# A change to a kernel

A Trainium2 kernel in raw Bass. Each change is traced through the code before it is run; then its result is given, and at the end why.

## The inputs

From the reference program:

~~~python
kernel_name = 'mk_prb_d1_jaxref_r8_94a32c'
~~~

The reference program's inputs, by name, type and shape:

~~~text
L0_attn_x: float32 [4, 1024, 128]
L0_attn_Wq: float32 [128, 128]
L0_attn_Wk: float32 [128, 64]
L0_attn_Wv: float32 [128, 64]
L0_attn_memory: float32 [64, 64]
L0_attn_memory_norm: float32 [64]
L0_attn_memory_weight: float32 [1]
L0_ffn_gw1: float32 [32, 128]
L0_ffn_gb1: float32 [32]
L0_ffn_gw2: float32 [8, 32]
L0_ffn_gb2: float32 [8]
L0_ffn_qWm: float32 [128, 128]
L0_ffn_qU: float32 [8, 128, 16]
L0_ffn_qS: float32 [8, 16]
L0_ffn_qV: float32 [8, 16, 128]
L0_ffn_qb: float32 [128]
L0_ffn_kWm: float32 [128, 128]
L0_ffn_kU: float32 [8, 128, 16]
L0_ffn_kS: float32 [8, 16]
L0_ffn_kV: float32 [8, 16, 128]
L0_ffn_kb: float32 [128]
L0_ffn_vWm: float32 [128, 128]
L0_ffn_vU: float32 [8, 128, 16]
L0_ffn_vS: float32 [8, 16]
L0_ffn_vV: float32 [8, 16, 128]
L0_ffn_vb: float32 [128]
L0_ffn_oWm: float32 [128, 128]
L0_ffn_oU: float32 [8, 128, 16]
L0_ffn_oS: float32 [8, 16]
L0_ffn_oV: float32 [8, 16, 128]
L0_ffn_ob: float32 [128]
~~~

## The kernel

This version passes the check below. Parts that the changes do not touch are left out, as marked.

~~~python
import concourse.bass as bass
from concourse import mybir
from contextlib import ExitStack
FP32 = mybir.dt.float32
BF16 = mybir.dt.bfloat16
ALU = mybir.AluOpType
ACT = mybir.ActivationFunctionType
AX = mybir.AxisListType
def attention_mix_kernel(nc, x, w_attn, w_main, u_t, v_er, s_er, b_qkv, b_o, g_w1, g_b1, g_w2, g_b2,
                         mem_aug, mem_w, ident_in, before_in, out):
    B, S, D = x.shape
    E = g_w2.shape[1]
    GH = g_w1.shape[1]
    HD = 8
    NH = D // HD
    T = S // 128
    J = 4
    HG = NH // J
    RG = 2 * HG
    RU = 2 * RG
    NG = B * RG
    NU = 2 * NG
    HQ = S // 2
    ST = HQ // 128
    GC = J * HD
    MW = D // 2 + 1
    SCALE = float(HD) ** -0.5
    EPS = 1e-5
    PARTS = 3
# ... lines 30 to 35 stand in the diff
    SHIFTS = 8
    JOB = 16 * PARTS
    q_parts = nc.dram_tensor("q_parts", (NG, J, PARTS, HD, S), BF16, kind="Internal").ap()
    k_parts = nc.dram_tensor("k_parts", (NG, J, PARTS, HD, S), BF16, kind="Internal").ap()
    ctx = ExitStack()
    with ctx:
        def sb(name, shape, dt=FP32):
            return ctx.enter_context(nc.sbuf_tensor(name, shape, dt))
        def sem(name):
            return ctx.enter_context(nc.semaphore(name))
# ... lines 46 to 59 left out
        ident = sb("ident", [128, 128])
        before = sb("before", [1, E, E])
# ... lines 62 to 90 left out
        mem_inv = sb("mem_inv", [128, 2, ST, 2])
        v_all = sb("v_all", [128, 2 * RG, T, J, HD])
        v_now = sb("v_now", [128, 2, T, J, 32])
        exp_q = sb("exp_q", [128, 2, 2, S], BF16)
        exp_k = sb("exp_k", [128, 2, 2, S], BF16)
# ... lines 96 to 106 stand in the diff
        mixed = sb("mixed", [128, T, D])
        psum = ctx.enter_context(nc.psum_tensor("psum", [128, 8 * 512], FP32))
        def bank(n, k=1):
            return psum[:, n * 512:(n + k) * 512]
        def slot(n):
            return bank(3 + 2 * (n % 2), 2)
        pv_bank = bank(7)
# ... lines 114 to 156 left out
        shift_loaded = sem("shift_loaded")
        v_staged = sem("v_staged")
        scores_ready = sem("scores_ready")
        exp_done = sem("exp_done")
        pv_done = sem("pv_done")
        pv_evac = sem("pv_evac")
        ring_full = sem("ring_full")
        ring_free = sem("ring_free")
        maxima_turned = sem("maxima_turned")
# ... lines 166 to 173 stand in the diff
        moe_ready = sem("moe_ready")
        mix_ready = sem("mix_ready")
        x_mixed = sem("x_mixed")
        out_summed = sem("out_summed")
        out_stored = sem("out_stored")
        last_stored = sem("last_stored")
        ACT_TAKES = 14
        GATE_STEPS = 12
        TAKE = {"x": 1, "q": 3, "k": 5, "v": 7}
        def take(name, part):
# ... lines 184 to 192 stand in the diff
            return 0 <= s < LAST
        def has_pv(s):
            return 0 <= s - 1 < LAST
        def turns_heads(u):
# ... lines 197 to 211 stand in the diff
        D_ROW = {3: ("out", 0), 4: ("hidden", 0), 5: ("logits", 0), 7: ("gates", 0), 8: ("weights", 0),
                 10: ("memory", 0), 11: ("memory", 1)}
        OF_OUTPUT = ("turn", "out", "share", "gather", "mix", "store")
# ... lines 215 to 217 left out
        def placed(table, u):
            if 0 <= u < NU and u % RU in table:
                name, part = table[u % RU]
                r = row_of(name, u // RU)
# ... lines 222 to 227 stand in the diff
                  (5, 7): [[("gate", 2)], [("gate", 3)]], (6, 0): [[("gate", 4)], [("gate", 5)]],
                  (6, 1): [[("gate", 6)], [("gate", 7)]], (6, 2): [[("gate", 8)], [("gate", 9)]],
                  (6, 4): [[("gate", 10)], [("gate", 11)]], (6, 5): [[("gate", 12)], [("gate", 13)]],
                  (7, 1): [[("elu", 0)], []], (7, 4): [[("elu", 1)], []],
                  (7, 7): [[("ug", 0), ("ug", 1)], [("ug", 2), ("ug", 3)]]}
        SCALAR = {(6, 0): [("gate exp", 0)], (6, 1): [("neg", 0)], (6, 2): [("neg", 1)], (6, 3): [("tanh", 0)],
                  (6, 4): [("tanh", 1)], (6, 6): [("exp", 0)], (6, 7): [("exp", 1)]}
        POOL = {(0, 5): [("gather", 0)], (1, 7): [("mix", 0)], (4, 0): [("store", 0)], (5, 7): [("split", 0)],
                (7, 7): [("split", 1)], (12, 0): [("memory", 0)], (12, 3): [("split", 2)], (13, 7): [("split", 3)]}
        T_FIRST = {-13: [("hidden", 0, bank(7))], -12: [("logits", 0, bank(7))], -10: [("memory", 0, bank(0, 2))],
                   -8: [("memory", 1, bank(0, 2))], -5: [("gates", 0, bank(2))], -3: [("weights", 0, bank(7))],
                   -2: [("q", 2, bank(0)), ("q", 3, bank(1))],
                   -1: [("k", 2, bank(2)), ("k", 3, bank(7)), ("v", 2, bank(0)), ("v", 3, bank(1))]}
        V_FIRST = {-13: [[("hidden", 0)], []], -12: [[("logits", 0)], [("gate", 2)]],
                   -11: [[("gate", 3)], [("gate", 4)]], -10: [[("memory", 0), ("gate", 5)], [("gate", 6)]],
                   -9: [[("gate", 7)], [("gate", 8)]], -8: [[("memory", 1), ("gate", 9)], [("gate", 10)]],
                   -7: [[("gate", 11)], [("gate", 12)]], -6: [[("gate", 13)], []], -5: [[("gates", 0)], []],
                   -4: [[("ug", 0), ("ug", 1), ("ug", 2), ("ug", 3)], []], -3: [[("weights", 0)], []]}
        def load_rows(eng, dst, at0, parts, runs, done):
            for block, count, part in runs:
                at = at0 + HD * block
                eng.dma_start(dst[at:at + HD * count, :, :],
                              parts[HD * part:HD * (part + count)]).then_inc(done, 16)
        def load_exp(eng, dst, slot_no, parts, group, runs):
            for h in range(2):
                rows = parts[group].rearrange("(p h) c d s -> h (c d) p s", h=2)[h]
                load_rows(eng, dst[:, slot_no, :, :], 64 * h, rows, runs, exp_loaded)
# ... lines 255 to 261 left out
        def store_parts(eng, k, b, done):
            for c, part in enumerate((part_hi[:, k, :], part_mid[:, k % 2, :], part_lo[:, k % 2, :])):
                dst, at = ((q_parts, c), (k_parts, PARTS - 1 - c))[k % 2]
                first = b * RG + (k // 2) * HG
                eng.dma_start(dst[first:first + HG, :, at, :, :].rearrange("g j d s -> (g j) d s"),
# ... lines 267 to 273 left out
        def _(sp):
# ... lines 275 to 284 left out
            load_exp(sp, exp_q, 0, q_parts, 0, Q_RUNS)
            load_exp(sp, exp_k, 0, k_parts, 0, K_RUNS)
            load_max(sp, 1)
# ... lines 288 to 300 stand in the diff
                    sp.wait_ge(scores_ready, J * 2 * T * g + 1)
                    load_exp(sp, exp_q, (g + 1) % 2, q_parts, g + 1, Q_RUNS)
                    load_exp(sp, exp_k, (g + 1) % 2, k_parts, g + 1, K_RUNS)
# ... lines 304 to 312 left out
            for h in range(2):
                sp.wait_ge(out_summed, B + h)
                sp.dma_start(out[B - 1, h * HQ:(h + 1) * HQ].rearrange("(t p) d -> p t d", p=128),
                             mixed[:, h * ST:(h + 1) * ST, :]).then_inc(last_stored, 16)
            sp.wait_ge(last_stored, 32)
            sp.wait_ge(out_stored, 16 * (B - 1))
        @block.gpsimd
        def _(pool):
# ... lines 321 to 329 left out
            for h in range(2):
                pool.memset(exp_k[64 * h + 32:64 * h + 64, :, :, :].bitcast(FP32), TWO_ONES).then_inc(exp_init, 1)
# ... lines 332 to 334 left out
            pool.memset(v_now[:, :, :, :, HD:HD + 1], 1.0).then_inc(init_done, 1)
            pool.wait_ge(init_done, 2)
            def stage_v(g):
# ... lines 338 to 341 left out
                pool.tensor_copy(v_now[:, g % 2, :, :, 0:HD], v_all[:, g % (2 * RG), :, :, :]).then_inc(v_staged, 1)
            def split(k, b):
# ... lines 344 to 355 left out
                pool.tensor_tensor(part_mid[:, k % 2, :], full[:, k, :], part_hi[:, k, :],
                                   ALU.subtract).then_inc(split_step, 1)
                pool.wait_ge(split_step, n + 2)
                pool.tensor_tensor(part_lo[:, k % 2, :], rest[:, :], part_mid[:, k % 2, :],
                                   ALU.subtract).then_inc(split_step, 1)
                pool.wait_ge(split_step, n + 3)
                store_parts(pool, k, b, q_or_k)
            def add_memory(b):
# ... lines 364 to 366 left out
                pool.tensor_tensor(am, am, ob_row[:, :].unsqueeze(1).to_broadcast([128, T, D]),
# ... lines 368 to 371 left out
            def gather(o, groups):
                for hg in groups:
                    pool.wait_ge(heads_taken, o * RU + RU // 2 + 2 * hg + 2)
                    pool.wait_ge(elu_ready, min(o + 2, B))
                    done = pool.tensor_copy(
                        ctx_b[:, :, hg * GC:(hg + 1) * GC].rearrange("p (h t) c -> p h t c", h=2),
                        ctx_all[:, (o % 2) * RU + RU // 2 + 2 * hg:(o % 2) * RU + RU // 2 + 2 * hg + 2, :, :])
                    if hg == groups[-1]:
                        done.then_inc(ctx_gathered, 1)
            def mix(o):
                pool.wait_ge(mix_ready, o + 1)
                pool.wait_ge(x_step, o * 2 + 2)
                pool.tensor_tensor(mixed[:, :, :], mixed[:, :, :], x_all[:, o * T:(o + 1) * T, :],
                                   ALU.add).then_inc(x_mixed, 1)
# ... lines 386 to 399 stand in the diff
                    r = row_of(name, b)
                    if r is None:
                        continue
                    if name == "gather":
                        gather(r, range(HG))
                    elif name == "mix":
                        mix(r)
                    elif name == "store":
                        store_out(r)
                    elif name == "split":
                        split(part, r)
                    elif name == "memory":
# ... lines 412 to 417 stand in the diff
            act.dma_start(w_a[:, :, :], w_attn).then_inc(w_first, 16)
            for dst, src in WEIGHTS:
                act.dma_start(dst, src).then_inc(w_loaded, 16)
            act.wait_ge(w_loaded, 16 * len(WEIGHTS))
            nc.scalar.activation(mw[:, 1:2], mw[:, 0:1], ACT.Exp, scale=-1.0).then_inc(gate_exp, 1)
            def empty(name, part, b, src):
                n = take(name, part)
                half = slice((part % 2) * HQ, (part % 2 + 1) * HQ)
                branch = part // 2
                if n == 3 and b > 0:
                    act.wait_ge(q_stored, b * (2 * JOB) - JOB)
                    act.wait_ge(k_stored, b * (2 * JOB) - JOB)
                    act.wait_ge(elu_ready, b)
                act.wait_ge(to_act, b * ACT_TAKES + n)
                if name == "x":
                    nc.scalar.activation(xnt[:, half], src, ACT.Identity,
                                         accum_out=pooled[:, part:part + 1]).then_inc(act_took, 1)
                elif name == "v":
                    tiles = slice((part % 2) * ST, (part % 2 + 1) * ST)
                    first = (b % 2) * RG + branch * HG
                    heads = v_all[:, first:first + HG, tiles, :, :].rearrange("p g t j d -> p t g (j d)")
                    nc.scalar.activation(heads, src.rearrange("p (t g c) -> p t g c", t=ST, g=HG),
                                         ACT.Identity).then_inc(act_took, 1)
                else:
                    k = 2 * branch + (name == "k")
                    off = bias[:, k % 2:k % 2 + 1] if branch else 0.0
                    nc.scalar.activation(full[:, k, half], src, ACT.Identity, bias=off).then_inc(act_took, 1)
            def round_hi(name, part):
                k = int(name == "k")
                half = slice(part * HQ, (part + 1) * HQ)
                act.wait_ge(act_took, take(name, part))
                done = nc.scalar.activation(part_hi[:, k, half], full[:, k, half], ACT.Identity)
                if part:
                    done.then_inc(hi_ready, 1)
            def prepare(name, part, b):
                half = slice(part * HQ, (part + 1) * HQ)
                if name == "gate exp":
                    act.wait_ge(gate_step, b * GATE_STEPS + 2)
                    nc.scalar.activation(gate_e[:, :], logits[:, :], ACT.Exp,
                                         bias=gate_s[:, 0:1]).then_inc(gate_exp, 1)
                elif name == "neg":
                    act.wait_ge(act_took, b * ACT_TAKES + take("q", 1))
                    nc.scalar.activation(elu_a[:, half], full[:, 0, half], ACT.Relu, scale=-1.0).then_inc(neg_ready, 1)
                elif name == "tanh":
                    act.wait_ge(neg_ready, b * 2 + (part + 1))
                    nc.scalar.activation(elu_t[:, half], elu_a[:, half], ACT.Tanh, scale=-0.5)
                elif name == "exp":
                    if b > 0:
                        act.wait_ge(x_step, b * 2)
                    nc.scalar.activation(elu_e[:, half], elu_a[:, half], ACT.Exp, scale=-1.0).then_inc(tanh_ready, 1)
            def empty_turned(h, o, src):
# ... lines 469 to 474 stand in the diff
            for n, name in enumerate(("x", "q", "k")):
                for h in range(2):
                    empty(name, h, 0, bank(2 + 2 * n + h))
                    if n:
                        round_hi(name, h)
            for name in ("neg", "tanh", "exp"):
                for h in range(2):
                    prepare(name, h, 0)
            for h in range(2):
                empty("v", h, 0, bank(h))
            for s in range(FIRST, 0):
                if s == -11:
                    prepare("gate exp", 0, 0)
# ... lines 488 to 513 stand in the diff
            first = (o % 2) * RU + RU // 2 + 2 * hg
            nc.scalar.activation(ctx_b[:, :, hg * GC:(hg + 1) * GC].rearrange("p (h t) c -> p h t c", h=2),
                                 ctx_all[:, first:first + 2, :, :], ACT.Identity).then_inc(ctx_gathered, 1)
            for h in range(2):
                empty_turned(h, o, bank(h))
        @block.tensor
        def _(pe):
            def taken(name, part, b):
                if name in TAKE:
                    pe.wait_ge(act_took, b * ACT_TAKES + take(name, part))
                elif name == "turn":
                    pe.wait_ge(ct_evac, b * 2 + part + 1)
                elif name == "hidden":
                    pe.wait_ge(hidden_ready, b + 1)
                elif name == "logits":
                    pe.wait_ge(gate_step, b * GATE_STEPS + 1)
                elif name == "gates":
                    pe.wait_ge(scale_taken, b + 1)
                elif name == "memory":
                    pe.wait_ge(memory_taken, b * 2 + part + 1)
                elif name == "weights":
                    pe.wait_ge(weights_ready, b + 1)
                elif name == "out":
                    pe.wait_ge(out_summed, b + 1)
            def prepare(name, part, b, dst):
                h, branch = part % 2, part // 2
                if name == "x":
                    pe.wait_ge(xn_ready, b * 2 + (h + 1))
                    for t in range(ST):
                        last = nc.tensor.transpose(dst[:, t * 128:(t + 1) * 128], xn[:, h * ST + t, :], ident[:, :])
                    last.then_inc(to_act, 1)
                elif name in ("q", "k"):
# ... lines 546 to 549 left out
                    nc.tensor.matmul(dst, w, xnt[:, h * HQ:(h + 1) * HQ], start=True, stop=True).then_inc(to_act, 1)
                elif name == "v":
                    w = (w_now if branch else w_a)[:, 2, :]
                    for t in range(ST):
                        rows = slice((h * ST + t) * 128, (h * ST + t + 1) * 128)
                        last = nc.tensor.matmul(dst[:, t * D:(t + 1) * D], xnt[:, rows], w, start=True, stop=True)
                    last.then_inc(to_act, 1)
                elif name == "hidden":
# ... lines 558 to 561 left out
                    for half in range(2):
                        last = nc.tensor.matmul(dst[0:GH, 0:1], gw1[:, :], pooled[:, half:half + 1],
                                                start=(half == 0), stop=(half == 1))
                    last.then_inc(hidden_full, 1)
# ... lines 566 to 569 left out
                elif name == "gates":
                    pe.wait_ge(gates_ready, b + 1)
                    nc.tensor.matmul(dst[:, 192:193], gate_rep[:, :, :].rearrange("b e r -> b (e r)"),
                                     ident[0:1, 0:1], start=True, stop=True).then_inc(gates_full, 1)
                elif name == "memory":
# ... lines 575 to 577 left out
                    for t in range(ST):
                        rows = slice((part * ST + t) * 128, (part * ST + t + 1) * 128)
                        last = nc.tensor.matmul(dst[:, 256 * t:256 * t + 2 * MW], elu_a[:, rows], mem_sb[:, :],
                                                start=True, stop=True)
                    last.then_inc(memory_full, 1)
                elif name == "weights":
                    pe.wait_ge(ug_ready, b + 1)
                    for w in range(4):
                        last = nc.tensor.matmul(dst[:, w * D:(w + 1) * D], v_sb[:, w, :], ug[:, w, :],
                                                start=True, stop=True)
                    last.then_inc(weights_full, 1)
                elif name == "turn":
                    pe.wait_ge(ctx_gathered, b + 1 + (b == B - 1))
                    for t in range(ST):
                        last = nc.tensor.transpose(dst[:, t * 128:(t + 1) * 128], ctx_b[:, h * ST + t, :],
                                                   ident[:, :])
                    last.then_inc(ct_ready, 1)
            def out_half(h, o, dst):
                pe.wait_ge(ct_evac, o * 2 + (h + 1))
                for t in range(ST):
                    rows = slice((h * ST + t) * 128, (h * ST + t + 1) * 128)
# ... lines 599 to 625 stand in the diff
                                          max_k[64 * c:64 * c + KR, mg % 2, 2 * p + h, :], start=True, stop=True)
                mm.then_inc(ring_full, 1)
# ... lines 628 to 646 stand in the diff
                u, t = q // T, q % T
                pe.wait_ge(exp_done, J * (q + 1))
                if t == 0:
                    if u >= 1:
                        pe.wait_ge(pv_evac, u)
                    if u % 2 == 0:
                        pe.wait_ge(v_staged, u // 2 + 1)
                for j in range(J):
# ... lines 655 to 672 stand in the diff
                for h in range(2):
                    prepare(name, h, 0, bank((2 + 2 * n + h) % 8))
            pe.wait_ge(act_took, 8)
            for s in range(FIRST, END):
                u, kt = s // T, s % T
                if s < 0:
                    for name, part, dst in T_FIRST.get(s, ()):
# ... lines 680 to 685 stand in the diff
                        elif (name, part) == ("k", 3):
                            taken("weights", 0, 0)
                        elif name == "v":
                            taken("q", part, 0)
                        prepare(name, part, 0, dst)
                if s == 0:
# ... lines 692 to 703 stand in the diff
                    scores(s, 2)
                if has_pv(s):
# ... lines 706 to 722 stand in the diff
                out_half(h, B - 1, bank(5 + h)).then_inc(moe_ready, 1)
        @block.vector
        def _(dve):
            def variance(part, k):
                for t in range(part.start, part.stop):
                    last = nc.vector.bn_stats(bn_st[:, t, :], x_all[:, t, :])
                last.then_inc(ln_step, 1)
                dve.wait_ge(ln_step, 5 * k + 1)
                for t in range(part.start, part.stop):
                    last = nc.vector.bn_aggr(bn_mv[:, t, :], bn_st[:, t, :])
                last.then_inc(ln_step, 1)
                dve.wait_ge(ln_step, 5 * k + 2)
                nc.vector.tensor_scalar(rstd[:, 1, part], bn_mv[:, part, 1], EPS, None, ALU.add).then_inc(pow_in, 1)
            def inverse_root(part, k):
                first, var, tmp = (rstd[:, i, part] for i in range(3))
                dve.wait_ge(pow_out, k + 1)
                nc.vector.tensor_tensor(tmp, first, first, ALU.mult).then_inc(ln_step, 1)
                dve.wait_ge(ln_step, 5 * k + 3)
                nc.vector.tensor_tensor(tmp, tmp, var, ALU.mult).then_inc(ln_step, 1)
                dve.wait_ge(ln_step, 5 * k + 4)
                nc.vector.tensor_scalar(tmp, tmp, -0.5, 1.5, ALU.mult, ALU.add).then_inc(ln_step, 1)
                dve.wait_ge(ln_step, 5 * k + 5)
                nc.vector.tensor_tensor(first, first, tmp, ALU.mult).then_inc(ln_done, 1)
                dve.wait_ge(ln_done, k + 1)
            def normalise(j, b):
                for t in (2 * j, 2 * j + 1):
                    at = b * T + t
                    last = nc.vector.tensor_scalar(xn[:, t, :], x_all[:, at, :], bn_mv[:, at, 0:1],
                                                   rstd[:, 0, at:at + 1], ALU.subtract, ALU.mult)
                if j % 2:
                    last.then_inc(xn_ready, 1)
# ... lines 754 to 759 left out
            for k in range(2):
# ... lines 761 to 763 left out
                nc.vector.tensor_tensor(first_rest, full[:, k, :], part_hi[:, k, :],
                                        ALU.subtract).then_inc(first_step, 1)
# ... lines 766 to 768 left out
                nc.vector.tensor_tensor(part_lo[:, k, :], first_rest, part_mid[:, k, :],
                                        ALU.subtract).then_inc(first_split, 1)
# ... lines 771 to 773 left out
            nc.vector.tensor_scalar(gw1[:, :], gw1[:, :], 1.0 / S, None, ALU.mult).then_inc(w_scaled, 1)
# ... lines 775 to 777 left out
            nc.vector.reciprocal(mw[:, 2:3], mw[:, 1:2]).then_inc(w_scaled, 1)
            dve.wait_ge(w_scaled, 3)
            nc.vector.tensor_scalar(mw[:, 3:4], mw[:, 2:3], -1.0, 1.0, ALU.mult, ALU.add).then_inc(w_scaled, 1)
            dve.wait_ge(w_scaled, 4)
            weighted = mem_sb[:, :].rearrange("p (a c) -> p a c", a=2)[:, :, 0:MW - 1]
            nc.vector.tensor_scalar(weighted, weighted, mw[:, 2:3], None, ALU.mult).then_inc(w_scaled, 1)
# ... lines 784 to 819 left out
            def prepare(name, part, b, src=None):
# ... lines 821 to 832 left out
                elif name == "gates":
                    dve.wait_ge(gates_full, b + 1)
                    nc.vector.tensor_scalar(gs[:, :], s_sb[:, :], src[:, 192:193], None,
                                            ALU.mult).then_inc(scale_taken, 1)
                elif name == "ug":
                    if part == 0:
                        dve.wait_ge(scale_taken, b + 1)
                    last = nc.vector.tensor_scalar(ug[:, part, :], u_sb[:, part, :], gs[:, part:part + 1], None,
                                                   ALU.mult)
                    if part == 3:
                        last.then_inc(ug_ready, 1)
                elif name == "elu" and part == 0:
                    dve.wait_ge(tanh_ready, b * 2 + 2)
                    nc.vector.scalar_tensor_tensor(elu_t[:, :], elu_e[:, :], 1.0, elu_t[:, :], ALU.add,
                                                   ALU.mult).then_inc(elu_step, 1)
# ... lines 848 to 851 left out
                elif name == "memory":
                    num = src.rearrange("p (t n) -> p t n", t=ST)[:, :, 0:2 * MW].rearrange(
                        "p t (a c) -> p t a c", a=2)
                    dve.wait_ge(memory_full, b * 2 + (part + 1))
                    nc.vector.reciprocal(mem_inv[:, part, :, :], num[:, :, :, MW - 1]).then_inc(memory_inv, 1)
                    dve.wait_ge(memory_inv, b * 2 + (part + 1))
                    nc.vector.tensor_tensor(a_mem[:, part * ST:(part + 1) * ST, :, :], num[:, :, :, 0:MW - 1],
                                            mem_inv[:, part, :, :].unsqueeze(3).to_broadcast([128, ST, 2, MW - 1]),
                                            ALU.mult).then_inc(memory_taken, 1)
                elif name == "weights":
                    dve.wait_ge(weights_full, b + 1)
                    nc.vector.tensor_tensor(wo_all[:, b, :], src[:, 3 * D:4 * D], w_m[:, 3, :], ALU.add)
# ... lines 864 to 871 stand in the diff
                        ctx_all[:, first:first + 2, :, :], mw[:, 3:4], None, ALU.mult)
                    if part == HG - 1:
                        last.then_inc(mix_ready, 1)
                elif name == "out":
                    dve.wait_ge(x_mixed, b + 1)
                    dve.wait_ge(moe_ready, b + 1)
                    nc.vector.tensor_tensor(mixed[:, :, :], src.rearrange("p (t d) -> p t d", t=T), mixed[:, :, :],
                                            ALU.add).then_inc(out_summed, 1)
            def work(table, key, point, b):
                for name, part in table.get(key, ((), ()))[point]:
                    r = row_of(name, b)
                    if r is not None:
                        prepare(name, part, r)
            def first_work(s, point):
                for name, part in V_FIRST.get(s, ((), ()))[point]:
                    src = [dst for n, q, dst in T_FIRST.get(s, ()) if (n, q) == (name, part)]
                    prepare(name, part, 0, *src)
            def maximum(s, h):
# ... lines 890 to 920 stand in the diff
            for s in range(FIRST, END):
                u, kt = s // T, s % T
                b, v = u // RU, u % RU
                for h in range(2):
                    if s < 0:
                        first_work(s, h)
                    elif s < LAST:
# ... lines 928 to 937 stand in the diff
            dve.wait_ge(x_mixed, B)
            for h in range(2):
                dve.wait_ge(moe_ready, B - 1 + h + 1)
                rows = mixed[:, h * ST:(h + 1) * ST, :]
                nc.vector.tensor_tensor(rows, bank(5 + h).rearrange("p (t d) -> p t d", t=ST), rows,
                                        ALU.add).then_inc(out_summed, 1)
def kernel(**inputs):
# ... lines 945 to 949 left out
    E, D, R = a["ffn_qU"].shape
# ... lines 951 to 978 left out
    for name, v in arrays.items():
        v = np.ascontiguousarray(v)
        maps[f"in_{name}"] = v
        args.append(nc.dram_tensor(f"in_{name}", v.shape, mybir.dt.from_np(v.dtype), kind="ExternalInput").ap())
# ... lines 983 to 986 left out
~~~

## The check

Each version is built for the chip and then run in the instruction-level simulator with its race detector on. The run must end, and the outputs must be finite and agree with the reference within bounds. A version can fail by a data race, a semaphore race, a deadlock, NaN or inf, wrong values, a read of memory that it has not written, or a refusal by the build. The simulator fills memory that was never written with NaN and refuses most reads of bytes that still belong to an earlier tile. The race detector takes semaphore waits and drains, with what follows from them, as order. Queue order serves between TensorE's matmuls and transposes, except in the row-tile case below; on another engine it does not order a compute instruction's write after an earlier compute instruction's read, whatever the distance. It also counts as data races, when nothing orders them, two engines on one PSUM bank and 32-partition quadrant, reads included; two matmuls from different row tiles of one tiling mode into one bank and quadrant; and two Pool instructions in which different Q7 cores both read or both write the same 16 partitions, the cores being counted from each operand's start partition. A wait on an engine's compute instruction covers its earlier compute instructions. Most reads of SBUF or PSUM bytes last written under another tensor's name are refused, padding included.

## Change 1, to the kernel above

~~~diff
--- before.py
+++ after.py
@@ -30,6 +30,7 @@
     TWO_ONES = 1.0 + 0x3F80 / 2 ** 23
     KR = 6 * HD
     KX = KR + 2
+    HEADS = ST * J * (HD + 1)
     Q_RUNS = [(0, 3, 0), (3, 2, 0), (5, 1, 0)]
     K_RUNS = [(0, 3, 0), (3, 2, 1), (5, 1, 2)]
     LOADS = 2 * (len(Q_RUNS) + len(K_RUNS))
@@ -96,11 +97,12 @@
         max_q = sb("max_q", [128, 2, J, S], BF16)
         max_k = sb("max_k", [128, 2, J, HQ], BF16)
         neg_max = sb("neg_max", [128, 2, 16])
-        shift_hi = sb("shift_hi", [16, 2, 128], BF16)
-        shift_lo = sb("shift_lo", [16, 2, 128], BF16)
+        top = sb("top", [128, 2, 16], BF16)
+        max_parts = sb("max_parts", [128, 2, 2, 16])
+        shift = sb("shift", [32, 2, 128], BF16)
+        heads_sb = sb("heads_sb", [128, 2, ST, J, HD + 1])
         p_exp = sb("p_exp", [128, 2, J, HQ])
         pv_sb = sb("pv_sb", [128, 2, HQ])
-        sum_inv = sb("sum_inv", [128, 2, ST, J])
         ctx_all = sb("ctx_all", [128, 2 * RU, ST, GC])
         ctx_b = elu_t[:, :].rearrange("p (t d) -> p t d", t=T)
         ctx_t = sb("ctx_t", [128, S])
@@ -166,8 +168,9 @@
         maxima_taken = sem("maxima_taken")
         heads_turned = sem("heads_turned")
         heads_taken = sem("heads_taken")
-        hi_done = sem("hi_done")
-        inv_done = sem("inv_done")
+        heads_copied = sem("heads_copied")
+        top_done = sem("top_done")
+        maxima_split = sem("maxima_split")
         ctx_gathered = sem("ctx_gathered")
         ct_ready = sem("ct_ready")
         ct_evac = sem("ct_evac")
@@ -184,9 +187,9 @@
             return TAKE[name] + part % 2 + 6 * (part // 2)
         LEAD = T + T // 2 + 1
         FIRST, LAST = -LEAD, NU * T
-        END = LAST + T // 2
+        END = LAST + 1
         N_MAX = 2 * LAST
-        K_TURN, K_ACT, K_DVE = 3, 5, 6
+        K_TURN, K_ACT, K_DVE = 4, 7, 2
         def has_max(s):
             return 0 <= s + LEAD < LAST
         def has_scores(s):
@@ -197,15 +200,6 @@
             return 0 <= u - 1 < NU
         def turns_maxima(u):
             return 0 <= u + 1 < NU
-        def max_slot(kt, h):
-            return 2 * kt + h + (kt > K_TURN) + (kt > K_DVE)
-        def score_turn(kt, j):
-            return J * kt + j + (kt > K_ACT or (kt == K_ACT and j >= 2))
-        def score_bank(kt, j):
-            return bank(score_turn(kt, j) % 3)
-        TURN_SLOT = slot(2 * K_TURN + 2)
-        DVE_SLOT = slot(2 * K_DVE + 3)
-        ACT_BANK = bank((J * K_ACT + 2) % 3)
         A_ROW = {0: ("x", 0), 1: ("turn", 0), 2: ("turn", 1), 3: ("x", 1), 4: ("q", 0), 5: ("q", 1), 6: ("k", 0),
                  7: ("k", 1), 8: ("v", 0), 9: ("v", 1), 10: ("q", 2), 11: ("q", 3), 12: ("k", 2), 13: ("k", 3),
                  14: ("v", 2), 15: ("v", 3)}
@@ -222,6 +216,25 @@
                 if r is not None:
                     return name, part, r
             return None
+        score_ring, slot_ring = [], []
+        for s in range(FIRST, LAST):
+            u, kt = s // T, s % T
+            if has_max(s):
+                slot_ring += [("max", 2 * (s + LEAD)), ("max", 2 * (s + LEAD) + 1)]
+            if kt == K_DVE and placed(D_ROW, u):
+                slot_ring.append(("task", u))
+            for j in range(J if has_scores(s) else 0):
+                score_ring.append(("score", J * s + j))
+                if j == 1 and kt == K_TURN:
+                    score_ring.append(("turn", u))
+                if j == 1 and kt == K_ACT and placed(A_ROW, u):
+                    score_ring.append(("task", u))
+        score_place = {entry: i for i, entry in enumerate(score_ring)}
+        slot_place = {entry: i for i, entry in enumerate(slot_ring)}
+        def score_bank(name, n):
+            return bank(score_place[name, n] % 3)
+        def max_slot(name, n):
+            return slot(slot_place[name, n])
         VECTOR = {(0, 0): [[("norm", 0)], []], (0, 2): [[("norm", 1)], []], (2, 0): [[("norm", 2)], []],
                   (2, 2): [[("norm", 3)], []], (1, 0): [[("share", 0)], []], (1, 1): [[("share", 1)], []],
                   (1, 2): [[("share", 2)], []], (1, 4): [[("share", 3)], []],
@@ -288,13 +301,13 @@
             def place_shift(unit):
                 sp.wait_ge(maxima_taken, unit + 1)
                 half, g = unit % 2, unit // 2
-                for c, src in enumerate((shift_hi, shift_lo)):
+                for c in range(2):
                     for h in range(2):
                         row = 64 * h + KR + c
                         for p in range(2):
-                            first = (2 * h + p) * ST
+                            first = 16 * c + (2 * h + p) * ST
                             sp.dma_start(exp_q[row:row + 1, g % 2, p, half * HQ:(half + 1) * HQ],
-                                         src[first:first + ST, half, :]).then_inc(shift_loaded, 16)
+                                         shift[first:first + ST, half, :]).then_inc(shift_loaded, 16)
             place_shift(0)
             for g in range(NG):
                 if g + 1 < NG:
@@ -386,14 +399,34 @@
             def store_out(o):
                 pool.wait_ge(out_summed, o + 1)
                 pool.dma_start(out[o].rearrange("(t p) d -> p t d", p=128), mixed[:, :, :]).then_inc(out_stored, 16)
+            def split_maxima(unit):
+                pool.wait_ge(ring_free, 16 * (unit + 1))
+                pool.tensor_copy(top[:, unit % 2, :], neg_max[:, unit % 2, :]).then_inc(top_done, 1)
+                pool.wait_ge(top_done, unit + 1)
+                if unit >= 2:
+                    pool.wait_ge(maxima_turned, unit - 1)
+                pool.tensor_copy(max_parts[:, unit % 2, 0, :], top[:, unit % 2, :])
+                pool.tensor_tensor(max_parts[:, unit % 2, 1, :], neg_max[:, unit % 2, :], top[:, unit % 2, :],
+                                   ALU.subtract).then_inc(maxima_split, 1)
+            def divide_heads(unit):
+                heads = heads_sb[:, unit % 2, :, :, :]
+                pool.wait_ge(heads_copied, unit + 1)
+                pool.tensor_tensor(ctx_all[:, unit % (2 * RU), :, :].rearrange("p t (j d) -> p t j d", j=J),
+                                   heads[:, :, :, 0:HD], heads[:, :, :, HD:HD + 1].to_broadcast([128, ST, J, HD]),
+                                   ALU.divide).then_inc(heads_taken, 1)
             stage_v(0)
             first_root(slice(T, B * T), 1)
+            split_maxima(0)
             add_memory(0)
             split(2, 0)
             split(3, 0)
             for s in range(LAST):
                 u, kt = s // T, s % T
                 b, v = u // RU, u % RU
+                if kt == 3 and turns_maxima(u):
+                    split_maxima(u + 1)
+                if kt == 5 and turns_heads(u):
+                    divide_heads(u - 1)
                 if kt == 2 and u % 2 == 0 and u // 2 + 1 < NG:
                     stage_v(u // 2 + 1)
                 for name, part in POOL.get((v, kt), ()):
@@ -412,6 +445,7 @@
                         add_memory(r)
             gather(B - 1, range(HG - 1))
             mix(B - 1)
+            divide_heads(NU - 1)
         @block.scalar
         def _(act):
             act.dma_start(ident[:, :], ident_in).then_inc(w_first, 16)
@@ -469,6 +503,19 @@
                 act.wait_ge(ct_ready, o * 2 + (h + 1))
                 nc.scalar.activation(ctx_t[:, h * HQ:(h + 1) * HQ], src, ACT.Identity,
                                      bias=bias[:, 2:3]).then_inc(ct_evac, 1)
+            def take_turned(u, src):
+                if turns_heads(u):
+                    if u >= 3:
+                        act.wait_ge(heads_taken, u - 2)
+                    act.wait_ge(heads_turned, u)
+                    nc.scalar.activation(heads_sb[:, (u - 1) % 2, :, :, :].rearrange("p t j c -> p (t j c)"),
+                                         src[:, 0:HEADS], ACT.Identity).then_inc(heads_copied, 1)
+                if turns_maxima(u):
+                    act.wait_ge(maxima_turned, u + 2)
+                    if u >= 1:
+                        act.wait_ge(shift_loaded, 16 * SHIFTS * u)
+                    nc.scalar.activation(shift[:, (u + 1) % 2, :], src[0:32, 256:384],
+                                         ACT.Identity).then_inc(maxima_taken, 1)
             def evacuate(unit):
                 act.wait_ge(pv_done, T * (unit + 1))
                 nc.scalar.activation(pv_sb[:, unit % 2, :], pv_bank, ACT.Identity).then_inc(pv_evac, 1)
@@ -488,26 +535,31 @@
                 for name, part, src in T_FIRST.get(s, ()):
                     if name in TAKE:
                         empty(name, part, 0, src)
+                if s == K_TURN - T:
+                    take_turned(-1, bank(0))
             for s in range(LAST):
                 u, kt = s // T, s % T
                 for j in range(J):
                     if j == 0 and s >= 2:
                         act.wait_ge(pv_done, s - 1)
                     act.wait_ge(scores_ready, J * s + j + 1)
-                    nc.scalar.activation(p_exp[:, s % 2, j, :], score_bank(kt, j), ACT.Exp,
+                    nc.scalar.activation(p_exp[:, s % 2, j, :], score_bank("score", J * s + j), ACT.Exp,
                                          scale=SCALE).then_inc(exp_done, 1)
+                    if j == 1 and kt == K_TURN:
+                        take_turned(u, score_bank("turn", u))
                     if j == 1 and kt == K_ACT and placed(A_ROW, u):
                         name, part, r = placed(A_ROW, u)
                         if name == "turn":
-                            empty_turned(part, r, ACT_BANK)
+                            empty_turned(part, r, score_bank("task", u))
                         else:
-                            empty(name, part, r, ACT_BANK)
+                            empty(name, part, r, score_bank("task", u))
                 if kt == 0 and u >= 1:
                     evacuate(u - 1)
                 for name, part in SCALAR.get((u % RU, kt), ()):
                     if u // RU + 1 < B:
                         prepare(name, part, u // RU + 1)
             evacuate(NU - 1)
+            take_turned(NU, bank(2))
             o, hg = B - 1, HG - 1
             act.wait_ge(heads_taken, NU)
             act.wait_ge(ctx_gathered, B)
@@ -599,27 +651,35 @@
                     last = nc.tensor.matmul(dst[:, t * 128:(t + 1) * 128], ctx_t[:, rows], wo_all[:, o, :],
                                             start=True, stop=True)
                 return last
+            def score_bank_free(name, n):
+                i = score_place[name, n]
+                if i >= 3:
+                    name, n = score_ring[i - 3]
+                    if name == "score":
+                        pe.wait_ge(exp_done, n + 1)
+                    elif name == "task":
+                        taken(*placed(A_ROW, n))
+                    elif turns_maxima(n):
+                        pe.wait_ge(maxima_taken, n + 2)
+                    else:
+                        pe.wait_ge(heads_copied, n)
+            def slot_free(name, n):
+                i = slot_place[name, n]
+                if i >= 2:
+                    name, n = slot_ring[i - 2]
+                    if name == "max":
+                        pe.wait_ge(ring_free, n + 1)
+                    else:
+                        taken(*placed(D_ROW, n))
             def maxima(s, h):
-                u, kt = s // T, s % T
                 n = 2 * (s + LEAD) + h
                 mu, mt = (s + LEAD) // T, (s + LEAD) % T
                 mg, half, p, t = mu // 2, mu % 2, mt // ST, mt % ST
-                if h == 0 and kt in (K_TURN + 1, K_DVE + 1):
-                    if n >= 1:
-                        pe.wait_ge(ring_free, n)
-                elif h == 1 and kt == K_TURN + 1:
-                    if turns_heads(u):
-                        pe.wait_ge(heads_taken, u)
-                    if turns_maxima(u):
-                        pe.wait_ge(maxima_taken, u + 2)
-                elif h == 1 and kt == K_DVE + 1 and placed(D_ROW, u):
-                    taken(*placed(D_ROW, u))
-                elif n >= 2:
-                    pe.wait_ge(ring_free, n - 1)
+                slot_free("max", n)
                 if half == 0 and mt == 0 and h == 0:
                     pe.wait_ge(max_loaded[mg % 2], 16 * LOADS * (mg // 2 + 1))
                 q0 = half * HQ + t * 128
-                dst = slot(max_slot(kt, h))
+                dst = max_slot("max", n)
                 for c in range(2):
                     mm = nc.tensor.matmul(dst[:, c * HQ:(c + 1) * HQ],
                                           max_q[64 * c:64 * c + KR, mg % 2, 2 * p + h, q0:q0 + 128],
@@ -628,19 +688,14 @@
             def scores(s, j):
                 u, kt = s // T, s % T
                 n = J * s + j
-                if kt == K_ACT + 1 and j == 0 and placed(A_ROW, u):
-                    taken(*placed(A_ROW, u))
-                elif kt == K_ACT and j >= 2:
-                    pe.wait_ge(exp_done, n - 1)
-                elif n >= 3:
-                    pe.wait_ge(exp_done, n - 2)
+                score_bank_free("score", n)
                 g, half = u // 2, u % 2
                 if kt == 0 and j == 0:
                     if half == 0:
                         pe.wait_ge(exp_loaded, 16 * LOADS * (g + 1))
                     pe.wait_ge(shift_loaded, 16 * SHIFTS * (u + 1))
                 at, p = 64 * (j % 2), j // 2
-                nc.tensor.matmul(score_bank(kt, j), exp_k[at:at + KX, g % 2, p, kt * 128:(kt + 1) * 128],
+                nc.tensor.matmul(score_bank("score", n), exp_k[at:at + KX, g % 2, p, kt * 128:(kt + 1) * 128],
                                  exp_q[at:at + KX, g % 2, p, half * HQ:(half + 1) * HQ],
                                  start=True, stop=True).then_inc(scores_ready, 1)
             def pv(q):
@@ -655,18 +710,19 @@
                     last = nc.tensor.matmul(pv_bank[32 * j:32 * j + 32, :], v_now[:, (u // 2) % 2, t, j, :],
                                             p_exp[:, q % 2, j, :], start=(t == 0), stop=(t == T - 1))
                 last.then_inc(pv_done, 1)
-            def turn(u):
-                pe.wait_ge(ring_free, min(2 * (T * u + K_TURN + LEAD) + 1, N_MAX))
+            def turn(u, dst):
                 if turns_heads(u):
-                    if u >= 2:
-                        pe.wait_ge(heads_taken, u - 1)
                     pe.wait_ge(pv_evac, u)
                     for t in range(ST):
-                        last = nc.tensor.transpose(TURN_SLOT[:, t * 128:(t + 1) * 128],
-                                                   pv_sb[:, (u - 1) % 2, t * 128:(t + 1) * 128], ident[:, :])
+                        last = nc.tensor.matmul(dst[:, t * J * (HD + 1):(t + 1) * J * (HD + 1)],
+                                                pv_sb[:, (u - 1) % 2, t * 128:(t + 1) * 128],
+                                                ident[:, :].rearrange("p (j c) -> p j c", j=J)[:, :, 0:HD + 1],
+                                                start=True, stop=True)
                     last.then_inc(heads_turned, 1)
                 if turns_maxima(u):
-                    nc.tensor.transpose(TURN_SLOT[0:16, 512:512 + 128], neg_max[:, (u + 1) % 2, :],
+                    pe.wait_ge(maxima_split, u + 2)
+                    nc.tensor.transpose(dst[0:32, 256:384],
+                                        max_parts[:, (u + 1) % 2, :, :].rearrange("p c n -> p (c n)"),
                                         ident[:, :]).then_inc(maxima_turned, 1)
             pe.wait_ge(w_first, 32)
             for n, name in enumerate(("x", "q", "k", "v")):
@@ -680,6 +736,8 @@
                         if (name, part) == ("memory", 1):
                             taken("memory", 0, 0)
                         elif (name, part) == ("q", 2):
+                            pe.wait_ge(maxima_taken, 1)
+                        elif (name, part) == ("q", 3):
                             taken("memory", 1, 0)
                         elif (name, part) == ("k", 2):
                             taken("gates", 0, 0)
@@ -692,12 +750,18 @@
                     pe.wait_ge(act_took, ACT_TAKES)
                 if has_max(s):
                     maxima(s, 0)
+                if s == K_TURN - T:
+                    taken("memory", 1, 0)
+                    turn(-1, bank(0))
                 if has_scores(s):
                     scores(s, 0)
                     scores(s, 1)
+                    if kt == K_TURN:
+                        score_bank_free("turn", u)
+                        turn(u, score_bank("turn", u))
                     if kt == K_ACT and placed(A_ROW, u):
-                        pe.wait_ge(exp_done, J * s)
-                        prepare(*placed(A_ROW, u), ACT_BANK)
+                        score_bank_free("task", u)
+                        prepare(*placed(A_ROW, u), score_bank("task", u))
                 if has_max(s):
                     maxima(s, 1)
                 if has_scores(s):
@@ -706,17 +770,17 @@
                     pv(s - 1)
                 if has_scores(s):
                     scores(s, 3)
-                if kt == K_TURN and (turns_heads(u) or turns_maxima(u)):
-                    turn(u)
                 if kt == K_DVE and placed(D_ROW, u):
-                    pe.wait_ge(ring_free, min(2 * (s + LEAD) + 1, N_MAX))
+                    slot_free("task", u)
                     name, part, r = placed(D_ROW, u)
+                    dst = max_slot("task", u)
                     if name == "out":
-                        out_half(0, r, DVE_SLOT[:, 0:512])
-                        out_half(1, r, DVE_SLOT[:, 512:1024]).then_inc(moe_ready, 1)
+                        out_half(0, r, dst[:, 0:512])
+                        out_half(1, r, dst[:, 512:1024]).then_inc(moe_ready, 1)
                     else:
-                        prepare(name, part, r, DVE_SLOT)
+                        prepare(name, part, r, dst)
             pe.wait_ge(exp_done, LAST * J)
+            turn(NU, bank(2))
             for h in range(2):
                 prepare("turn", h, B - 1, bank(h))
             for h in range(2):
@@ -864,8 +928,10 @@
                     nc.vector.tensor_tensor(w_now[:, :, :], src[:, 0:3 * D].rearrange("p (w o) -> p w o", w=3),
                                             w_m[:, 0:3, :], ALU.add).then_inc(weights_ready, 1)
                 elif name == "share":
-                    if part == 0 and b > 0:
-                        dve.wait_ge(out_stored, b * 16)
+                    if part == 0:
+                        dve.wait_ge(heads_taken, b * RU + RU // 2)
+                        if b > 0:
+                            dve.wait_ge(out_stored, b * 16)
                     first = (b % 2) * RU + 2 * part
                     last = nc.vector.tensor_scalar(
                         mixed[:, :, part * GC:(part + 1) * GC].rearrange("p (h t) c -> p h t c", h=2),
@@ -890,31 +956,11 @@
                 n = 2 * (s + LEAD) + h
                 mu, mt = (s + LEAD) // T, (s + LEAD) % T
                 col = 8 * h + mt
+                if mt == 0 and h == 0 and mu >= 2:
+                    dve.wait_ge(maxima_split, mu - 1)
                 dve.wait_ge(ring_full, n + 1)
-                nc.vector.tensor_reduce(neg_max[:, mu % 2, col:col + 1], slot(max_slot(s % T, h)), AX.X, ALU.max,
+                nc.vector.tensor_reduce(neg_max[:, mu % 2, col:col + 1], max_slot("max", n), AX.X, ALU.max,
                                         negate=True).then_inc(ring_free, 1)
-            def take_turned(u):
-                heads = TURN_SLOT[:, 0:512].rearrange("p (t j c) -> p t j c", t=ST, j=J)
-                turned = TURN_SLOT[0:16, 512:512 + 128]
-                if turns_heads(u):
-                    dve.wait_ge(heads_turned, u)
-                    nc.vector.reciprocal(sum_inv[:, (u - 1) % 2, :, :], heads[:, :, :, HD]).then_inc(inv_done, 1)
-                if turns_maxima(u):
-                    dve.wait_ge(maxima_turned, u + 2)
-                    if u >= 1:
-                        dve.wait_ge(shift_loaded, 16 * SHIFTS * u)
-                    nc.vector.tensor_copy(shift_hi[:, (u + 1) % 2, :], turned).then_inc(hi_done, 1)
-                if turns_heads(u):
-                    dve.wait_ge(inv_done, u)
-                    nc.vector.tensor_tensor(
-                        ctx_all[:, (u - 1) % (2 * RU), :, :].rearrange("p t (j d) -> p t j d", j=J),
-                        heads[:, :, :, 0:HD],
-                        sum_inv[:, (u - 1) % 2, :, :].unsqueeze(3).to_broadcast([128, ST, J, HD]),
-                        ALU.mult).then_inc(heads_taken, 1)
-                if turns_maxima(u):
-                    dve.wait_ge(hi_done, u + 2)
-                    nc.vector.tensor_tensor(shift_lo[:, (u + 1) % 2, :], turned, shift_hi[:, (u + 1) % 2, :],
-                                            ALU.subtract).then_inc(maxima_taken, 1)
             prepare("elu", 0, 0)
             prepare("elu", 1, 0)
             inverse_root(slice(T, B * T), 1)
@@ -928,10 +974,8 @@
                         work(VECTOR, (v, kt), h, b)
                     if has_max(s):
                         maximum(s, h)
-                if kt == K_TURN and (turns_heads(u) or turns_maxima(u)):
-                    take_turned(u)
                 if kt == K_DVE and placed(D_ROW, u):
-                    prepare(*placed(D_ROW, u), DVE_SLOT)
+                    prepare(*placed(D_ROW, u), max_slot("task", u))
                 if s == LAST - T // 2:
                     for part in range(HG):
                         prepare("share", part, B - 1)
~~~

### Trace

1. The diff in order.
- Constants and buffers: adds HEADS and SBUF tensors top, max_parts, shift [32,2,128] BF16 and heads_sb. Drops shift_hi, shift_lo and sum_inv.
- Semaphores: heads_copied, top_done and maxima_split replace hi_done and inv_done.
- Schedule: END = LAST+1, K_TURN 4, K_ACT 7, K_DVE 2. Formula slots become lists score_ring (banks 0-2) and slot_ring (banks 3-6).
- place_shift reads `shift` rows 16c+(2h+p)*ST.
- Pool gains split_maxima and divide_heads, which increments heads_taken.
- ScalarE gains take_turned, which copies PSUM to heads_sb and shift and increments heads_copied and maxima_taken.
- PE gains score_bank_free and slot_free. turn now writes one score bank, heads by matmul at columns 0:144 and maxima at [0:32, 256:384]. Preamble turn(-1) uses bank 0 and the final turn(NU) bank 2.
- VectorE: share waits heads_taken, maximum waits maxima_split, and its take_turned is removed.

2. Sizes. A 512-wide score bank and the [128, S] layouts give HQ=512, S=1024, T=8, ST=4, D=128, J=4, HG=4, RU=16, LEAD=13. HEADS = 4*4*9 = 144, so columns 0:144 and 256:384 lie in one 512-column bank. Growth in SBUF per partition is about 64 B for top, 256 B for max_parts and 1152 B for heads_sb, against a 128 B sum_inv dropped. This is small.

3. Slot ring. At s=-13 the entries are max 0 and max 1, and PE issues maxima(s,0), then maxima(s,1). At kt=2 the task comes last on PE, in the list and on VectorE. slot_free takes the entry two back: ring_free n+1 for a max, taken(...) for a task. At the end, max 2*LAST-1 falls at s=LAST-14, kt=2, u=NU-2. D_ROW has no row 14 or 15, so no task follows. The final out_half writes banks 5 and 6. Is it behind VectorE's last reads? split_maxima(NU-1) waits ring_free 16*NU = 2*LAST, and PE's turn(NU-2) waits maxima_split NU. That chain closes it.

4. Score ring. At u=0, kt=4 the order is score 16, score 17, turn 0, score 18, score 19, the same on PE and ScalarE. Reusing a turn bank waits maxima_taken n+2, which follows the head copy on ScalarE. For u=NU-1 it waits heads_copied NU-1, the value after that unit's copy. The bank is handed on correctly to its next user.

5. Maxima timing. Unit u+1's last maximum is at s=8u+2, Pool splits at kt=3, and PE turns at kt=4. For unit 0 the last maximum is at s=-6 and the turn at s=-4. Bank 0 there held memory part 1, and PE waits `taken("memory", 1, 0)`. q part 2 at s=-2 then waits maxima_taken 1. Nothing circular appears: the new Pool calls wait for work that PE and VectorE issue earlier.

6. Maxima layout. A column is 8h+mt = (2h+p)*4+t. max_parts flattens to 16c+column, giving 32 rows, and the DMA reads 16c+(2h+p)*4 for 4 rows of 128, which is 512 values. hi goes to row KR and lo to KR+1. This agrees.

7. WAR on neg_max, top and max_parts. maximum for mu=2 waits maxima_split 1, so unit 0 is split first. The next top write waits ring_free, which follows that VectorE wait. max_parts waits maxima_turned unit-1. The RAW on top is covered by top_done. The two max_parts writes hit disjoint columns and both start at partition 0.

8. Heads. The moving operand is ident viewed as [128,4,32][:, :, 0:9], 36 columns, so out[q, 9j+c] = pv[32j+c, q]. That matches the `t j c` view in divide_heads. The zero products need finite pv rows 9 to 31 of each block. The v_now initialisation is partly in left-out lines. Pool touches only SBUF here, as the PSUM rule of the Trainium skill page "PSUM — Partial Sum Buffer" requires. heads_sb reuse waits heads_taken u-2, unit u-3's division.

9. ctx_all readers. share for image b needs units 0..7 of it and waits heads_taken b*16+8. gather at (0,5) needs heads_taken 16(o+1), and `divide_heads(u - 1)` runs just before it at kt=5. Reuse after 32 units follows mix_ready, which Pool waits for, and ctx_gathered through PE and ScalarE to heads_copied.

10. The turn itself, at u=1, kt=4. PE runs four head matmuls into dst, with `last.then_inc(heads_turned, 1)` bringing it to 1. It then executes `pe.wait_ge(maxima_split, u + 2)` (3) and transposes into `dst[0:32, 256:384]`, incrementing maxima_turned. ScalarE runs `act.wait_ge(heads_turned, u)` (1) and at once reads `src[:, 0:HEADS]` on 128 partitions. Only after that copy does it wait maxima_turned 3.

11. Is the ScalarE head copy ordered against the PE maxima transpose? The copy's wait covers the matmuls alone. The transpose's wait is on Pool, whose split_maxima(2) waits ring_free 48, its own top_done and maxima_turned 1. None of these depends on heads_copied 1. PE has no wait on heads_copied between the two writes. Neither direction is ordered.

12. Do they conflict? dst is one bank, since score_bank returns a single bank. The transpose writes partitions 0 to 31, quadrant 0, and the copy reads quadrant 0 of the same bank. Columns 0:144 and 256:384 are disjoint, but the Trainium skill page "PSUM — Partial Sum Buffer" says accesses by two engines collide per bank and quadrant, disjoint columns included. Before the change the maxima lay at TURN_SLOT 512:640, the slot's second bank, so reading heads during that transpose was separate. The merge into one bank removes the separation.

13. How often: every u with both turns, 1 to NU-2. turn(-1), turn(0) and turn(NU) each do one half and are clean. The detector needs only missing order, so timing does not hide it.

14. Weighing. Ring bookkeeping, layout and semaphore counts close, and no cycle of waits or unwritten read shows in the printed lines. The unordered pair of step 11 is certain on every schedule, first at u=1, kt=4. The forecast is a PSUM bank conflict reported as a data race. What remains is chiefly left-out initialisation and the builder's view of the 4x9 moving operand.

Verdict before the run: it fails with a data race (chance of passing: 5 in 100).

### Result

The version was refused by the build.

~~~text
AssertionError: tensor_tensor on nc.gpsimd: divide with in0 dt.float32, in1 dt.float32 and out dt.float32 has no Pool-engine datapath: with a floating-point out the Pool engine runs only pow, or add, subtract and mult on floating-point inputs (neuron-cc: NCC_IBIR766 "the Pool engine only supports pow/add/subtract/mult for float TensorTensor", or NCC_IXCG966 / NCC_IXCG083 when in0 is a 32- or 64-bit integer); use nc.vector.tensor_tensor
  line 1028, in kernel: attention_mix_kernel(nc, *args, out)
  line 332, in attention_mix_kernel: @block.gpsimd
  line 429, in _: divide_heads(u - 1)
  line 414, in divide_heads: pool.tensor_tensor(ctx_all[:, unit % (2 * RU), :, :].rearrange("p t (j d) -> p t j d", j=J),
~~~

## Trying a fix

No step of the trace found this refusal. `divide_heads`, reached through `divide_heads(u - 1)`, gives `pool.tensor_tensor` the operator `ALU.divide` with fp32 inputs and output. The message allows the Pool engine only pow, add, subtract and mult there. Change 1 set it off by replacing VectorE's reciprocal and mult with that one instruction. The other printed Pool arithmetic uses add or subtract. A repair can invert the 16 sums per partition elsewhere. VectorE can do so in `heads_sb` after `heads_copied`, as the passing version did from PSUM, leaving Pool the multiplication and ScalarE the evacuation. VectorE pays one small reciprocal per unit. Behind the refusal stands the race of steps 10 to 12, so the patch also puts the `maxima_turned` wait before the head copy.

~~~diff
--- before.py
+++ after.py
@@ -170,4 +170,5 @@
         heads_taken = sem("heads_taken")
         heads_copied = sem("heads_copied")
+        sums_inverted = sem("sums_inverted")
         top_done = sem("top_done")
         maxima_split = sem("maxima_split")
@@ -411,8 +412,8 @@
             def divide_heads(unit):
                 heads = heads_sb[:, unit % 2, :, :, :]
-                pool.wait_ge(heads_copied, unit + 1)
+                pool.wait_ge(sums_inverted, unit + 1)
                 pool.tensor_tensor(ctx_all[:, unit % (2 * RU), :, :].rearrange("p t (j d) -> p t j d", j=J),
                                    heads[:, :, :, 0:HD], heads[:, :, :, HD:HD + 1].to_broadcast([128, ST, J, HD]),
-                                   ALU.divide).then_inc(heads_taken, 1)
+                                   ALU.mult).then_inc(heads_taken, 1)
             stage_v(0)
             first_root(slice(T, B * T), 1)
@@ -505,4 +506,6 @@
                                      bias=bias[:, 2:3]).then_inc(ct_evac, 1)
             def take_turned(u, src):
+                if turns_maxima(u):
+                    act.wait_ge(maxima_turned, u + 2)
                 if turns_heads(u):
                     if u >= 3:
@@ -512,5 +515,4 @@
                                          src[:, 0:HEADS], ACT.Identity).then_inc(heads_copied, 1)
                 if turns_maxima(u):
-                    act.wait_ge(maxima_turned, u + 2)
                     if u >= 1:
                         act.wait_ge(shift_loaded, 16 * SHIFTS * u)
@@ -962,4 +964,8 @@
                 nc.vector.tensor_reduce(neg_max[:, mu % 2, col:col + 1], max_slot("max", n), AX.X, ALU.max,
                                         negate=True).then_inc(ring_free, 1)
+            def invert_sums(unit):
+                sums = heads_sb[:, unit % 2, :, :, HD]
+                dve.wait_ge(heads_copied, unit + 1)
+                nc.vector.reciprocal(sums, sums).then_inc(sums_inverted, 1)
             prepare("elu", 0, 0)
             prepare("elu", 1, 0)
@@ -977,7 +983,10 @@
                 if kt == K_DVE and placed(D_ROW, u):
                     prepare(*placed(D_ROW, u), max_slot("task", u))
+                if kt == K_TURN and turns_heads(u):
+                    invert_sums(u - 1)
                 if s == LAST - T // 2:
                     for part in range(HG):
                         prepare("share", part, B - 1)
+            invert_sums(NU - 1)
             dve.wait_ge(x_mixed, B)
             for h in range(2):
~~~

Pool now only multiplies, after `sums_inverted`, and reuse of `heads_sb` still follows `heads_taken`, which covers the reciprocal too. `invert_sums` runs once per unit: NU - 1 times in the loop and once after it. The head copy waits for the maxima transpose, which waits for nothing that ScalarE does later, so no cycle appears. The remaining risks are the builder's view of the 4 by 9 moving operand, left-out lines and an ordering gap that the refusal hid. Chance of passing: 77 in 100.

The patched version passed the check.

The run confirms that the build accepts the Pool multiplication and the 4 by 9 moving operand, and that the check passes; the patched version was not run on a chip. The patch cures the fault. It gives up division wholly on Pool: VectorE takes a reciprocal per unit again. The earlier `maxima_turned` wait gives up the overlap of head copy and maxima transpose, and no run tested that hunk alone.

## Why change 1 failed

The rule that decides comes from the build: a floating-point `tensor_tensor` on Pool has a short list of operations, and division is not on it. Before the change these lines were protected because the normalisation ran on VectorE, as a reciprocal into `sum_inv` and then a multiplication, so Pool met no division here.

On a chip. The build refuses this version, so no program exists and nothing reaches a chip.

The trace in hindsight. Step 8 went wrong. It closed Pool's new instruction with "Pool touches only SBUF here", testing the memory and never the ALU operation; step 9 then built on it. The printed `ALU.divide`, moved to Pool from a VectorE reciprocal and multiply, was the place to stop. Step 14 named the 4x9 moving operand as the builder risk instead; the patched version builds with it unchanged.

The race of steps 10 to 13 never ran, since the refusal came first, and no run had the old wait order with the refusal gone. By the printed waits and the stated bank rule it likely stood: ScalarE's head copy waited `heads_turned`, and from u = 3 also `heads_taken`, and neither orders it against the PE transpose into the same bank and quadrant. In the patched version `take_turned` waits `maxima_turned` before the head copy.

Step 2 left out `shift`, 512 B against 1024 B for the dropped pair. Step 13 omitted `turn(NU - 1)`, which also turns heads only.

To carry over. When a change moves arithmetic to Pool, check the ALU operation together with the dtypes of inputs and output, besides the operands' memory: a float32 divide in tensor_tensor is refused there, while a multiply by a reciprocal taken on VectorE is accepted.
